# A change to a kernel

A Trainium2 kernel in raw Bass for eight cores. Each change is traced through the code before it is run; then its result is given, and at the end why.

## The reference

~~~python
import numpy as np
import jax
import jax.numpy as jnp
def _softmax(x, axis=-1):
    return jax.nn.softmax(x, axis=axis)
def _gelu(x):
    return jax.nn.gelu(x, approximate=True)
def _silu(x):
    return jax.nn.silu(x)
def _sigmoid(x):
    return jax.nn.sigmoid(x)
def _layernorm(x, axis=-1, eps=1e-5):
    m = jnp.mean(x, axis=axis, keepdims=True)
    v = jnp.var(x, axis=axis, keepdims=True)
    return (x - m) / jnp.sqrt(v + eps)
def _scatter_add(tgt, idx, src, axis=0):
    return tgt.at[idx].add(src)
def _segment_sum(src, seg, n):
    return jax.ops.segment_sum(src, seg, n)
kernel_name = 'mk_seq_preln_d1_jaxref_2048_5c7816'
def setup_inputs(seed: int = 0):
    np.random.seed(seed)
    _w = jnp.asarray
    def _L0_attn_setup():
        import jax, jax.numpy as jnp
        import numpy as np
        B, S, H = (2, 2048, 2048)
        NH, HD = (16, H // 16)
        WINDOW = 1024
        THETA = 10000.0
        EPS = 1e-06
        def rmsnorm(x, w):
            var = jnp.mean(jnp.square(x), axis=-1, keepdims=True)
            return x * jax.lax.rsqrt(var + EPS) * w
        def rope(x, cos, sin):
            d2 = x.shape[-1] // 2
            x1, x2 = (x[..., :d2], x[..., d2:])
            c = cos[None, :, None, :]
            s = sin[None, :, None, :]
            return jnp.concatenate([x1 * c - x2 * s, x2 * c + x1 * s], axis=-1)
        key = jax.random.key(seed)
        k1, k2, k3 = jax.random.split(key, 3)
        sc = 1.0 / np.sqrt(H)
        return {'hidden_states': jax.random.normal(k1, (B, S, H), dtype=jnp.float32), 'Wqkv': jax.random.normal(k2, (H, 3 * H), dtype=jnp.float32) * sc, 'q_norm_w': jnp.ones((H,), dtype=jnp.float32), 'k_norm_w': jnp.ones((H,), dtype=jnp.float32), 'Wo': jax.random.normal(k3, (H, H), dtype=jnp.float32) * sc}
    _L0_attn_in = _L0_attn_setup()
    def _L0_ffn_setup():
        import jax, jax.numpy as jnp
        import numpy as np
        def ternary_quantize(t, threshold, scale):
            return jnp.where(t > threshold, scale, jnp.where(t < -threshold, -scale, 0.0)).astype(t.dtype)
        key = jax.random.key(seed)
        k1, k2, k3 = jax.random.split(key, 3)
        B, S, D = (4, 4096, 2048)
        x = jax.random.normal(k1, (B, S, D), dtype=jnp.float32)
        weight = jax.random.normal(k2, (D, D), dtype=jnp.float32) * 0.02
        rram_variation = jax.random.normal(k3, (D, D), dtype=jnp.float32) * 0.05
        return {'x': x, 'weight': weight, 'rram_variation': rram_variation}
    _L0_ffn_in = _L0_ffn_setup()
    _d = {
        "L0_attn_hidden_states": _L0_attn_in["hidden_states"],
        "L0_attn_Wqkv": _L0_attn_in["Wqkv"],
        "L0_attn_q_norm_w": _L0_attn_in["q_norm_w"],
        "L0_attn_k_norm_w": _L0_attn_in["k_norm_w"],
        "L0_attn_Wo": _L0_attn_in["Wo"],
        "L0_ffn_weight": _L0_ffn_in["weight"],
        "L0_ffn_rram_variation": _L0_ffn_in["rram_variation"],
    }
    _x0 = _d["L0_attn_hidden_states"]
    _d["L0_attn_hidden_states"] = jax.random.normal(jax.random.fold_in(jax.random.key(seed), 1), (1, 8192, 2048), dtype=_x0.dtype)
    del _x0
    return _d
def reference(L0_attn_hidden_states, L0_attn_Wqkv, L0_attn_q_norm_w, L0_attn_k_norm_w, L0_attn_Wo, L0_ffn_weight, L0_ffn_rram_variation):
    def _L0_attn_ref(hidden_states, Wqkv, q_norm_w, k_norm_w, Wo):
        import jax, jax.numpy as jnp
        import numpy as np
        B, S, H = (2, 2048, 2048)
        NH, HD = (16, H // 16)
        WINDOW = 1024
        THETA = 10000.0
        EPS = 1e-06
        def rmsnorm(x, w):
            var = jnp.mean(jnp.square(x), axis=-1, keepdims=True)
            return x * jax.lax.rsqrt(var + EPS) * w
        def rope(x, cos, sin):
            d2 = x.shape[-1] // 2
            x1, x2 = (x[..., :d2], x[..., d2:])
            c = cos[None, :, None, :]
            s = sin[None, :, None, :]
            return jnp.concatenate([x1 * c - x2 * s, x2 * c + x1 * s], axis=-1)
        b, s, h = hidden_states.shape
        qkv = hidden_states @ Wqkv
        q, k, v = jnp.split(qkv, 3, axis=-1)
        q = rmsnorm(q, q_norm_w)
        k = rmsnorm(k, k_norm_w)
        q = q.reshape(b, s, NH, HD)
        k = k.reshape(b, s, NH, HD)
        v = v.reshape(b, s, NH, HD)
        inv_freq = 1.0 / THETA ** (jnp.arange(0, HD, 2, dtype=jnp.float32) / HD)
        freqs = jnp.arange(s, dtype=jnp.float32)[:, None] * inv_freq[None, :]
        cos, sin = (jnp.cos(freqs), jnp.sin(freqs))
        q = rope(q, cos, sin)
        k = rope(k, cos, sin)
        q_idx = jnp.arange(s)[:, None]
        k_idx = jnp.arange(s)[None, :]
        mask = (q_idx >= k_idx) & (q_idx - k_idx <= WINDOW - 1)
        scale = 1.0 / np.sqrt(HD)
        scores = jnp.einsum('bqhd,bkhd->bhqk', q, k) * scale
        scores = jnp.where(mask[None, None, :, :], scores, jnp.float32(-jnp.inf))
        probs = jax.nn.softmax(scores, axis=-1)
        o = jnp.einsum('bhqk,bkhd->bqhd', probs, v).reshape(b, s, h)
        return o @ Wo
    def _L0_ffn_ref(x, weight, rram_variation):
        import jax, jax.numpy as jnp
        import numpy as np
        def ternary_quantize(t, threshold, scale):
            return jnp.where(t > threshold, scale, jnp.where(t < -threshold, -scale, 0.0)).astype(t.dtype)
        TH_X, SC_X = (0.33, 0.5)
        TH_W, SC_W = (0.2, 0.6)
        x_q = ternary_quantize(x, TH_X, SC_X)
        w_q = ternary_quantize(weight, TH_W, SC_W)
        w_rram = w_q + rram_variation
        return jnp.einsum('bsd,od->bso', x_q, w_rram)
    x = L0_attn_hidden_states
    x = x + _L0_attn_ref(_layernorm(x, axis=-1), L0_attn_Wqkv, L0_attn_q_norm_w, L0_attn_k_norm_w, L0_attn_Wo)
    x = x + _L0_ffn_ref(_layernorm(x, axis=-1), L0_ffn_weight, L0_ffn_rram_variation)
    return x
~~~

## The kernel

This version passes the check below. Parts that the changes do not touch are left out, as marked.

~~~python
import numpy as np
import ml_dtypes
import concourse.bass as bass
import concourse.mybir as mybir
from concourse.bass_utils import run_bass_kernel_spmd
F32 = mybir.dt.float32
BF16 = mybir.dt.bfloat16
AF = mybir.ActivationFunctionType
ALU = mybir.AluOpType
bfdt = ml_dtypes.bfloat16
NCORES = 8
S, D = 8192, 2048
NH = 16
NT = 16
NQ = 8
LN_EPS = 1e-5
RMS_EPS = 1e-6
THETA = 10000.0
NEG = -1e30
V0, Q0, K0, V1, V2, V3, END = 0, 16, 48, 112, 128, 144, 160
BLOCKS = ([(8, V0, Q0)] + [(c, Q0 + 8 * c, Q0 + 8 * (c + 1)) for c in range(4)]
          + [(4 + c, K0 + 16 * c, K0 + 16 * (c + 1)) for c in range(4)]
          + [(9, V1, V2), (10, V2, V3), (11, V3, END)])
HEADS = [12, 13, 14, 15, 0, 1, 2, 3, 4, 5, 6, 7, 8, 9, 10, 11]
POS = {h: p for p, h in enumerate(HEADS)}
V_ORDER = [("T", 0), (0, 0), (0, 1), ("T", 1), (1, 0), (1, 1), (0, 2), (1, 2), ("T", 2), (2, 0), (2, 1), (2, 2), (0, 3), (1, 3), (2, 3),
           ("T", 3), ("V", 3), ("T", 4), ("V", 4), ("T", 5)]
for _t in range(6, NT):
    V_ORDER += [("T", _t), ("V", _t - 1)]
V_ORDER += [("V", NT - 1)]
NSTEP = NH * NQ
NPAIR = NSTEP // 2
NFF = 64
NFF_B = 44
NFF_K = 56
FF_LATE = {6: 56, 7: 57, 8: 58, 9: 59, 15: 60, 16: 61, 17: 62, 18: 63}
FF_AT = {}
ROPEQ_AT = {}
def plan():
    slots = [Q0 + 5, Q0 + 7]
    for c in range(1, 4):
        slots += [Q0 + 8 * c + o for o in (1, 3, 5, 7)]
    for p in range(NH):
        ROPEQ_AT[53 + 36 * p // 15] = p
    slots += [49, 51]
    for g in range(53, 96):
        if g not in ROPEQ_AT:
            slots += [g] * (2 if g == 64 else 1)
    slots += list(range(97, 109))
    assert len(slots) == NFF_K and sum(g < 96 for g in slots) == NFF_B
    for u, g in enumerate(slots):
        FF_AT.setdefault(g, []).append(u)
plan()
def build_nc():
    nc = bass.Bass("TRN2", target_bir_lowering=False)
    x_d = nc.dram_tensor("x_all", [NT * 128, D], F32, kind="ExternalInput").ap()
    wqkv_d = nc.dram_tensor("wqkv", [12, 128, 8192], F32, kind="ExternalInput").ap()
    wo_d = nc.dram_tensor("wo", [4, 128, 8192], F32, kind="ExternalInput").ap()
    wfT_d = nc.dram_tensor("wfT", [4, 128, 8192], F32, kind="ExternalInput").ap()
    rrT_d = nc.dram_tensor("rrT", [4, 128, 8192], F32, kind="ExternalInput").ap()
    qkw_d = nc.dram_tensor("qkw", [128, 2 * NH], F32, kind="ExternalInput").ap()
    cos_d = nc.dram_tensor("cosT", [128, 2048], F32, kind="ExternalInput").ap()
    sin_d = nc.dram_tensor("sinT", [128, 2048], F32, kind="ExternalInput").ap()
    role_d = nc.dram_tensor("role", [1, 1], mybir.dt.int32, kind="ExternalInput").ap()
    mask_d = nc.dram_tensor("mask", [128, 1280], BF16, kind="ExternalInput").ap()
    y_d = nc.dram_tensor("y", [NQ * 128, D], F32, kind="ExternalOutput").ap()
    vhbm = nc.dram_tensor("vhbm", [3, 128, 8192], BF16, kind="Internal").ap()
    qhbm = nc.dram_tensor("qhbm", [NH, 128, 1024], BF16, kind="Internal").ap()
    ffhbm = nc.dram_tensor("ffhbm", [4, 128, 8192], BF16, kind="Internal").ap()
    ident_dram = nc.inline_tensor(np.eye(128, dtype=bfdt), name="ident_c")
    ones_dram = nc.inline_tensor(np.ones((128, 128), dtype=bfdt), name="ones_c")
    bias_np = np.tile(np.array([LN_EPS, RMS_EPS, 128.0 * RMS_EPS], dtype=np.float32)[None, :], (128, 1))
    bias_dram = nc.inline_tensor(bias_np, name="bias_c")
    def sb(name, shape, dtype):
        return nc.alloc_sbuf_tensor(name, shape, dtype).ap()
    RA = sb("RA", [128, 32768], BF16)
    RB = sb("RB", [128, 32768], BF16)
    RC = sb("RC", [128, 16384], BF16)
    RW = sb("RW", [128, 16384], BF16)
    stg = sb("stg", [128, 4096], BF16)
    sq = sb("sq", [128, 1024], F32)
    tmp = sb("tmp", [128, 1024], BF16)
    ident = sb("ident", [128, 128], BF16)
    ones = sb("ones", [128, 128], BF16)
    qkw = sb("qkw_s", [128, 2 * NH], F32)
    bias = sb("bias", [128, 3], F32)
    bnst = sb("bnst", [128, 48], F32)
    mv = sb("mv", [128, 4], F32)
    std = sb("std", [128, 2], F32)
    rs = sb("rs", [128, 2], F32)
    nmr = sb("nmr", [128, 2], F32)
# ... lines 92 to 96 left out
    ps = nc.alloc_psum_tensor("ps", [128, 4096], F32).ap()
    psb = ps.bitcast(BF16)
    nc.const_aps.register(F32, LN_EPS, bias[:, 0:1])
    nc.const_aps.register(F32, RMS_EPS, bias[:, 1:2])
    nc.const_aps.register(F32, 128.0 * RMS_EPS, bias[:, 2:3])
    RA32, RB32, RC32, RW32 = (r.bitcast(F32) for r in (RA, RB, RC, RW))
    stg32 = stg.bitcast(F32)
    def xslot(t):
        o = (0, 2048, 4096, 6144, 10240, 12288, 14336)[t % 7]
        return RB32[:, o:o + 2048]
    def xln(t):
        return RB[:, 16384 + 2048 * (t % 2):16384 + 2048 * (t % 2 + 1)]
    def xlnT(d, tok, n):
        return RA[:, 2048 * d + tok:2048 * d + tok + n]
    def rows(region, width, off, stride, n, m):
        return bass.AP(region.tensor, off, [[width, 128], [stride, n], [1, m]])
    def bank(b):
        return ps[:, 512 * b:512 * (b + 1)]
    def bankb(b, n):
        return psb[:, 1024 * b:1024 * b + n]
    def vbank(g):
        return bank({END - 6: 5, END - 5: 6, END - 4: 5, END - 3: 6, END - 2: 7, END - 1: 7}.get(g, g % 3))
    def wslot(b):
        return RW[:, 8192 * (b % 2):8192 * (b % 2 + 1)]
    def kT(h, tok, n):
        return RB[:, 2048 * h + tok:2048 * h + tok + n]
    def qT(p, tok, n):
        return RC[:, 1024 * p + tok:1024 * p + tok + n]
    def vstg(n):
        return stg[:, 512 * (n % 4):512 * (n % 4 + 1)]
    QACC = [3, 4]
    KACC = [6, 7, 3, 4]
    ONESB = [5, 5, 5, 6, 7, 3]
    q_hl = [RB[:, 16384 + 512 * i:16384 + 512 * (i + 1)] for i in range(4)]
    q_root = [RB32[:, 8192 + 512 * i:8192 + 512 * (i + 1)] for i in range(2)]
    q_rawc, q_raws = RB32[:, 9216:10240], RB32[:, 10240:11264]
# ... lines 133 to 138 left out
    def sqs(n):
        return sq[:, 512 * (n % 2):512 * (n % 2 + 1)]
    def fw(k):
        if k < NFF_B // 2:
            return RB32[:, 12288 + 1024 * (k % 2):12288 + 1024 * (k % 2 + 1)]
        return RC32[:, 4096 + 1024 * (k % 2):4096 + 1024 * (k % 2 + 1)]
    def fr(k):
        if k < NFF_B // 2:
            return RB32[:, 14336 + 1024 * (k % 2):14336 + 1024 * (k % 2 + 1)]
        return RC32[:, 6144 + 1024 * (k % 2):6144 + 1024 * (k % 2 + 1)]
    def fo(u):
        if u >= NFF_K:
            return stg[:, 2048 + 512 * (u % 4):2048 + 512 * (u % 4 + 1)]
        return stg[:, 512 * (u % 8):512 * (u % 8 + 1)]
    mask_first, mask_last, mask_all = RW[:, 0:128], RW[:, 128:256], RW[:, 256:1280]
    def sm(n):
        c = 640 + 1152 * (n % 2)
        return RW32[:, c:c + 1152]
    sqb = sq.bitcast(BF16)
    def place(n, l):
        if n % 2 == 0:
            return 8 if l == 4 else l - (l > 4)
        return 0 if l == 4 else l + (l < 4)
    def prob(n):
        if n % 7 == 2:
            return stg[:, 2560:3712]
        if n % 7 == 3:
            return sqb[:, 0:1152]
        o = (5888, 7040, 0, 0, 10752, 11904, 13056)[n % 7]
        return RW[:, o:o + 1152]
    def pT_place(m):
        return (stg, 4096, 0) if m % 2 == 0 else (RW, 16384, 8192)
    def pT_even(m):
        r, w, o = pT_place(m)
        return rows(r, w, o, 256, 8, 128)
    def pT_odd_words(m):
        r, w, o = pT_place(m)
        return rows(stg32 if w == 4096 else RW32, w // 2, (o + 384) // 2, 128, 8, 64)
    def pT_ninth_words(m):
        r, w, o = pT_place(m)
        return rows(stg32 if w == 4096 else RW32, w // 2, (o + 2048) // 2, 192, 2, 64)
    def pT_in(m, u):
        r, w, o = pT_place(m)
        c0, c1 = (0, 128) if u == 0 else (128, 256) if u == 9 else (0, 256)
        return r[:, o + 256 * u + c0:o + 256 * u + c1]
    VBASE = [0, 8192, 24576]
    def vtile(h, t):
        c, o = h // 4, 128 * (h % 4)
        if c == 3:
            return RC[:, 8192 + 512 * t + o:8192 + 512 * t + o + 128]
        return RA[:, VBASE[c] + 512 * t + o:VBASE[c] + 512 * t + o + 128]
    def scores(n):
        return ps[:, 0:1152] if n % 2 == 0 else ps[:, 1408:2560]
    WOB = [24576, 0, 8192, 16384]
    def x2(j, c0, n):
        return RA32[:, 2048 * j + c0:2048 * j + c0 + n]
    def xq(j):
        return stg[:, 2048 * (j % 2):2048 * (j % 2 + 1)]
    def ffw(c, d):
        if c < 2:
            return RW[:, 8192 * c + 512 * d:8192 * c + 512 * (d + 1)]
        return RB[:, 8192 * (c - 2) + 512 * d:8192 * (c - 2) + 512 * (d + 1)]
    def sem(name):
        return nc.alloc_semaphore(name)
    c_in = [sem(f"c_in{i}") for i in range(5)]
    x0_in = [sem(f"x0_in{i}") for i in range(4)]
    x_in = [sem(f"x_in{i}") for i in range(7)]
    ln_bn, ln_aggr, ln_std, ln_rcp, ln_rs, ln_out = (sem(n) for n in ("ln_bn", "ln_aggr", "ln_std", "ln_rcp", "ln_rs", "ln_out"))
    xt6_pe, xt7_pe, xt6_out, xt7_out = (sem(n) for n in ("xt6_pe", "xt7_pe", "xt6_out", "xt7_out"))
    w_in = [[sem(f"w_in{s}{k}") for k in range(4)] for s in range(2)]
    pj_mm, pj_free = sem("pj_mm"), sem("pj_free")
    v0_spill = [sem(f"v0_spill{i}") for i in range(4)]
    v_spill = [sem(f"v_spill{i}") for i in range(4)]
    rms_acc, hl_out, ones_mm, rms_std, tab = (sem(n) for n in ("rms_acc", "hl_out", "ones_mm", "rms_std", "tab"))
    rms_ln = sem("rms_ln")
    qtab_in = [sem("qtab_in0"), sem("qtab_in1")]
    ktab_in = [sem(f"ktab_in{i}") for i in range(4)]
    q_rope, k_rope = sem("q_rope"), sem("k_rope")
# ... lines 217 to 228 left out
        sem(n) for n in ("even_pe", "odd_pe", "ninth_pe", "even_out", "odd_out", "ninth_out", "pv_mm", "o_out"))
# ... lines 230 to 233 left out
        sem(n) for n in ("wo_mm", "x2_out", "l2_bn", "l2_aggr", "l2_std", "l2_thr", "l2_gt", "xq_out"))
# ... lines 235 to 237 left out
    with nc.Block() as block:
        @block.sync
        def _(e):
            e.dma_start(out=bias[:], in_=bias_dram.ap()).then_inc(c_in[0], 16)
            e.dma_start(out=role[:], in_=role_d).then_inc(c_in[4], 16)
            e.dma_start(out=ident[:], in_=ident_dram.ap()).then_inc(c_in[1], 16)
            e.wait_ge(w_in[0][3], 16)
            e.dma_start(out=ones[:], in_=ones_dram.ap()).then_inc(c_in[2], 16)
            e.dma_start(out=qkw[:], in_=qkw_d).then_inc(c_in[3], 16)
            for t in range(NT):
                e.wait_ge(pj_free, t + 1)
                e.dma_start(out=vhbm[0][:, 512 * t:512 * (t + 1)], in_=vstg(t)).then_inc(v0_spill[t % 4], 16)
            def ff_load(k):
                c, i = divmod(k, 8)
                if k >= 2:
                    e.wait_ge(ff_out, 2 * k - 2)
                e.dma_start(out=fw(k), in_=wfT_d[c][:, 1024 * i:1024 * (i + 1)]).then_inc(fw_in[k % 2], 16)
                e.dma_start(out=fr(k), in_=rrT_d[c][:, 1024 * i:1024 * (i + 1)]).then_inc(fr_in[k % 2], 16)
            e.wait_ge(pj_mm, Q0 + 2)
            ff_load(0)
            e.wait_ge(pj_mm, Q0 + 4)
            ff_load(1)
            for g in range(Q0, V1):
                if g == Q0 + 20:
                    e.dma_start(out=q_rawc, in_=cos_d[:, 1024:2048]).then_inc(qtab_in[0], 16)
                    e.dma_start(out=q_raws, in_=sin_d[:, 1024:2048]).then_inc(qtab_in[1], 16)
                for u in FF_AT.get(g, []):
                    if u % 2 and u // 2 + 2 < NFF_K // 2:
                        if u // 2 + 2 == NFF_B // 2:
                            e.wait_ge(q_spill[1], 16 * 8)
                        ff_load(u // 2 + 2)
                    if u % 4 == 3:
                        q = u // 4
                        e.wait_ge(ff_out, u + 1)
                        e.dma_start(out=ffhbm[q // 4][:, 2048 * (q % 4):2048 * (q % 4 + 1)],
                                    in_=stg[:, 2048 * (q % 2):2048 * (q % 2 + 1)]).then_inc(ff_spill[q % 2], 16)
                if g in ROPEQ_AT:
                    p = ROPEQ_AT[g]
# ... lines 276 to 279 left out
            for g in range(V1, V3):
                c, t = 1 + (g - V1) // 16, g % 16
                if g < V1 + 4:
                    s = slice(512 * t, 512 * (t + 1))
                    e.dma_start(out=k_rawc[:, s], in_=cos_d[:, s]).then_inc(ktab_in[t], 16)
                    e.dma_start(out=k_raws[:, s], in_=sin_d[:, s]).then_inc(ktab_in[t], 16)
                e.wait_ge(pj_free, g + 1)
                e.dma_start(out=vhbm[c][:, 512 * t:512 * (t + 1)], in_=vstg(g)).then_inc(v_spill[g % 4], 16)
            e.wait_ge(pj_mm, V3)
            e.dma_start(out=RW[:, 0:1280], in_=mask_d).then_inc(mask_in, 16)
            e.wait_ge(k_rope, 32)
            e.dma_start(out=rows(RC, 16384, 4096, 1024, 4, 1024),
                        in_=bass.AP(qhbm.tensor, 4 * 131072, [[1024, 128], [131072, 4], [1, 1024]])).then_inc(q_back[0], 16)
            e.wait_ge(pj_mm, END)
            for i in range(4):
                e.wait_ge(v0_spill[i], 16 * 4)
                e.wait_ge(v_spill[i], 16 * 8)
            for c, n in ((0, 4), (1, 18)):
                e.wait_ge(pv_mm, n)
                e.dma_start(out=RA[:, VBASE[c]:VBASE[c] + 8192], in_=vhbm[c]).then_inc(v_back[c], 16)
            e.wait_ge(pv_mm, 32)
            e.dma_start(out=rows(RC, 16384, 8192, 1024, 8, 1024),
                        in_=bass.AP(qhbm.tensor, 8 * 131072, [[1024, 128], [131072, 8], [1, 1024]])).then_inc(q_back[1], 16)
            e.wait_ge(pv_mm, 48)
            e.dma_start(out=RA[:, VBASE[2]:VBASE[2] + 8192], in_=vhbm[2]).then_inc(v_back[2], 16)
            for j in (4, 5):
                e.dma_start(out=x2(j, 0, 2048), in_=x_d[1024 + 128 * j:1152 + 128 * j, :]).then_inc(xr_in[j], 16)
            for c, j0 in ((0, 0), (1, 2), (2, 6)):
                e.wait_ge(pv_mm, 64 + 32 * c)
                for j in (j0, j0 + 1):
                    e.dma_start(out=x2(j, 0, 2048), in_=x_d[1024 + 128 * j:1152 + 128 * j, :]).then_inc(xr_in[j], 16)
            for i in range(2):
                e.wait_ge(ff_spill[i], 16 * 7)
# ... lines 313 to 329 left out
        def _(e):
            def w_load(b):
                c, g0, g1 = BLOCKS[b]
                if b >= 2:
                    e.wait_ge(pj_mm, BLOCKS[b - 2][2] + (6 if b == 9 else 0))
                for k in range(4):
                    if b == 10 and k == 3:
                        e.wait_ge(tab, 12)
                        ffl_load(28)
                        ffl_load(29)
                    if (6 <= b <= 8 and k) or b == 10:
                        e.wait_ge(pj_mm, BLOCKS[b - 2][2] + 3 * k + (2 if b == 10 else 0))
                    e.dma_start(out=wslot(b)[:, 2048 * k:2048 * (k + 1)],
                                in_=wqkv_d[c][:, 2048 * k:2048 * (k + 1)]).then_inc(w_in[b % 2][k], 16)
            def x_load(t):
                if t >= 7:
                    e.wait_ge(ln_out, t - 6)
                e.dma_start(out=xslot(t), in_=x_d[128 * t:128 * (t + 1), :]).then_inc(x_in[t % 7], 16)
            for k in range(4):
                e.dma_start(out=xslot(0)[:, 512 * k:512 * (k + 1)],
                            in_=x_d[0:128, 512 * k:512 * (k + 1)]).then_inc(x0_in[k], 16)
            for k in range(4):
                e.dma_start(out=wslot(0)[:, 2048 * k:2048 * (k + 1)],
                            in_=wqkv_d[8][:, 2048 * k:2048 * (k + 1)]).then_inc(w_in[0][k], 16)
                x_load(k + 1)
            for t in range(5, NT):
                x_load(t)
            w_load(1)
            def ffl_load(k):
                c, i = divmod(k, 8)
                e.dma_start(out=fw(k), in_=wfT_d[c][:, 1024 * i:1024 * (i + 1)]).then_inc(fwl_in[k % 2], 16)
                e.dma_start(out=fr(k), in_=rrT_d[c][:, 1024 * i:1024 * (i + 1)]).then_inc(frl_in[k % 2], 16)
            def ffl_store(q):
                e.wait_ge(ff_out, 4 * q + 4)
                e.dma_start(out=ffhbm[q // 4][:, 2048 * (q % 4):2048 * (q % 4 + 1)],
                            in_=stg[:, 2048:4096]).then_inc(ffl_spill[q % 2], 16)
            for b in range(2, 11):
                w_load(b)
# ... lines 368 to 373 left out
            def wo_load(c, k):
                e.dma_start(out=RB[:, WOB[c] + 2048 * k:WOB[c] + 2048 * (k + 1)],
                            in_=wo_d[c][:, 2048 * k:2048 * (k + 1)]).then_inc(wo_in[c], 16)
            for n in range(NSTEP):
                e.wait_ge(p_rcp, n + 1)
                e.tensor_scalar(out=prob(n), in0=prob(n), scalar1=rinv[:, n % 8:n % 8 + 1], scalar2=1.0, op0=ALU.mult,
                                op1=ALU.mult).then_inc(p_out, 1)
                if n >= 36 and n % 32 in (4, 8, 12, 16):
                    c = n // 32 - 1
                    e.wait_ge(s_mm, 32 * (c + 1))
# ... lines 384 to 389 left out
            wo_load(3, 3)
        @block.tensor
        def _(e):
            def w_wait(b, k):
                e.wait_ge(w_in[b % 2][k], 16 * (b // 2 + 1))
            def bank_free(g):
                if g >= 3:
                    e.wait_ge(pj_free, g - 2)
            def v_group(b, g, t):
                if b == 0:
                    e.wait_ge(xt6_out, g + 1)
                    e.wait_ge(xt7_out, g + 1)
                if g < END - 6:
                    bank_free(g)
                elif g == END - 6:
                    e.wait_ge(rms_std, 6)
                elif g in (END - 4, END - 3):
                    e.wait_ge(pj_free, g - 1)
                elif g == END - 1:
                    e.wait_ge(pj_free, g)
                for d in range(16):
                    if t == 0 and d % 4 == 0:
                        w_wait(b, d // 4)
                    m = e.matmul(vbank(g), xlnT(d, 128 * t, 128), wslot(b)[:, 512 * d:512 * (d + 1)],
                                 start=(d == 0), stop=(d == 15))
                m.then_inc(pj_mm, 1)
            def x_transpose(i):
                e.wait_ge(ln_out, i + 1)
                for d in range(16):
                    if d == 0 and i >= 1:
                        e.wait_ge(xt6_out, i)
                    if d == 8 and i >= 1:
                        e.wait_ge(xt7_out, i)
                    m = e.transpose(psb[:, 6144 + 128 * d:6144 + 128 * (d + 1)], xln(i)[:, 128 * d:128 * (d + 1)], ident[:])
                    if d == 7:
                        m.then_inc(xt6_pe, 1)
                m.then_inc(xt7_pe, 1)
            def v_quarter(i, k):
                if k == 0:
                    e.wait_ge(xt6_out, i + 1)
                if k == 2:
                    e.wait_ge(xt7_out, i + 1)
                w_wait(0, k)
                for d in range(4 * k, 4 * k + 4):
                    m = e.matmul(bank(i), xlnT(d, 128 * i, 128), wslot(0)[:, 512 * d:512 * (d + 1)],
                                 start=(d == 0), stop=(d == 15))
                if k == 3:
                    m.then_inc(pj_mm, 1)
            def qk_group(b, g, hh, tok, first):
                bank_free(g)
                for d in range(16):
                    if first and d % 4 == 0:
                        w_wait(b, d // 4)
                    m = e.matmul(bank(g % 3), wslot(b)[:, 512 * d + 128 * hh:512 * d + 128 * (hh + 1)],
                                 xlnT(d, tok, 512), start=(d == 0), stop=(d == 15))
                m.then_inc(pj_mm, 1)
            def sum_rows(n, hl):
                if n == 0:
                    e.wait_ge(c_in[2], 16)
                e.wait_ge(hl_out, 2 * (n + 1))
                if n in (1, 2):
                    e.wait_ge(rms_std, n)
                e.matmul(bank(ONESB[n]), ones[:], hl[0], start=True, stop=False)
                e.matmul(bank(ONESB[n]), ones[:], hl[1], start=False, stop=True).then_inc(ones_mm, 1)
            e.wait_ge(c_in[4], 16)
            has_halo = e.value_load(role[0:1, 0:1])
            def program(halo):
                e.wait_ge(c_in[1], 16)
                for what, t in V_ORDER:
                    if what == "T":
                        x_transpose(t)
                    elif what == "V":
                        v_group(0, t, t)
                    else:
                        v_quarter(what, t)
                for c in range(4):
                    for hh in range(4):
                        for g in range(2):
                            qk_group(1 + c, Q0 + 8 * c + 2 * hh + g, hh, 1024 + 512 * g, hh == 0 and g == 0)
                for c in range(4):
                    for hh in range(4):
                        for g in range(4):
                            n = K0 + 16 * c + 4 * hh + g
                            qk_group(5 + c, n, hh, 512 * g, hh == 0 and g == 0)
                            if n == 49:
                                sum_rows(0, q_hl[0:2])
                            if n == 51:
                                sum_rows(1, q_hl[2:4])
                for c in range(3):
                    for t in range(NT if c < 2 else NT - 4):
                        n = V1 + 16 * c + t
                        v_group(9 + c, n, t)
                        if n in (113, 114):
                            for g in (2 * (n - 113), 2 * (n - 113) + 1):
                                sum_rows(2 + g, k_hl[2 * g:2 * g + 2])
                def q_ap(n):
                    p, j = divmod(n, NQ)
                    return qT(p, 128 * j, 128)
                def s_part(n, base, k0, k1):
                    p, j = divmod(n, NQ)
                    cut = min(max(NQ - j, k0), k1) if not halo else k0
                    masked = [(0, mask_first)] if k0 == 0 and cut == 0 else []
                    if k1 == 9:
                        masked.append((8, mask_last))
# ... lines 494 to 502 left out
                def s_ready(n):
                    p, j = divmod(n, NQ)
                    if j == 0:
                        e.wait_ge(k_rope, 2 * (p + 1))
                    if n == 32:
                        e.wait_ge(q_back[0], 16)
                    if n == 64:
                        e.wait_ge(q_back[1], 16)
                def s_wide(n):
                    if n % 2:
                        s_ready(n)
                    if n % 2 == 0:
                        s_part(n, 0, 0, 4)
                        s_part(n, -128, 5, 9).then_inc(s_mm, 1)
                    else:
                        s_part(n, 1536, 0, 4)
                        s_part(n, 1408, 5, 9)
                def s_last(n):
                    if n % 2 == 0:
                        s_ready(n)
                        s_part(n, 512, 4, 5)
                    else:
                        s_part(n, 896, 4, 5).then_inc(s_mm, 1)
                e.wait_ge(mask_in, 16)
                e.wait_ge(pj_free, END - 6)
                def wo_part(n, p0, p1):
                    j, c = divmod(n, 4)
                    for p in range(p0, p1):
                        h = HEADS[p]
                        m = e.matmul(bank(n % 4), qT(p, 128 * j, 128), RB[:, WOB[c] + 512 * h:WOB[c] + 512 * (h + 1)],
                                     start=(p == 0), stop=(p == NH - 1))
                    if p1 == NH:
                        m.then_inc(wo_mm, 1)
# ... lines 536 to 549 left out
                def t_tile(col, n, l):
                    b = 128 * place(n, l)
                    return e.transpose(psb[:, col:col + 128], prob(n)[:, b:b + 128], ident[:])
                def t_even(m):
                    e.wait_ge(p_out, 2 * m + 1)
                    if m == 0:
                        e.wait_ge(pj_free, END - 3)
                    else:
                        e.wait_ge(ninth_out, m)
                    for l in range(8):
                        mm = t_tile(5120 + 128 * l, 2 * m, l)
                    mm.then_inc(even_pe, 1)
                def t_ninth(m):
                    e.wait_ge(p_out, 2 * m + 2)
                    e.wait_ge(even_out, m + 1)
                    t_tile(5120, 2 * m, 8)
                    t_tile(5248, 2 * m + 1, 8).then_inc(ninth_pe, 1)
                def t_odd(m):
                    if m == 0:
                        e.wait_ge(pj_free, END - 2)
                    else:
                        e.wait_ge(odd_out, m)
                    for l in range(8):
                        mm = t_tile(6144 + 128 * l, 2 * m + 1, l)
                    mm.then_inc(odd_pe, 1)
                def attention():
# ... lines 576 to 579 left out
                    for k in range(NPAIR + 4):
# ... lines 581 to 593 left out
                        if k >= 4:
                            if k == 4:
                                e.wait_ge(pj_free, END)
                            pv_part(k - 4)
                        if 0 <= k - 2 < NPAIR:
# ... lines 599 to 624 left out
                for c in range(4):
                    for j in range(NQ):
# ... lines 627 to 631 left out
                        if 4 <= n < 8:
                            e.wait_ge(x2_out, 25 + n)
                        elif n >= 8:
                            e.wait_ge(y_res, n - 7)
                        for d in range(16):
                            m = e.matmul(bank((n + 4) % 8), qT(d, 128 * j, 128), ffw(c, d), start=(d == 0), stop=(d == 15))
                        m.then_inc(ff_mm, 1)
            with e.If(has_halo == 0):
                program(False)
            with e.Else():
                program(True)
        @block.scalar
        def _(e):
            e.wait_ge(c_in[0], 16)
            def v_evac(g):
                e.wait_ge(pj_mm, g + 1)
                if g < Q0 and g >= 4:
                    e.wait_ge(v0_spill[g % 4], 16 * (g // 4))
                if g == V1:
                    e.wait_ge(ff_spill[0], 16 * 7)
                if V1 + 4 <= g < V3:
                    e.wait_ge(v_spill[g % 4], 16 * ((g - V1) // 4))
                dst = vstg(g) if g < V3 else RC[:, 8192 + 512 * (g - V3):8192 + 512 * (g - V3 + 1)]
                e.copy(dst, vbank(g)).then_inc(pj_free, 1)
            def ln_root(i):
                e.wait_ge(ln_aggr, i + 1)
                e.activation(out=std[:, i % 2:i % 2 + 1], in_=mv[:, 2 * (i % 2) + 1:2 * (i % 2) + 2], func=AF.Sqrt,
                             bias=LN_EPS).then_inc(ln_std, 1)
            def ln_apply(i):
                e.wait_ge(ln_rs, i + 1)
                if i >= 2:
                    e.wait_ge(xt7_pe, i - 1)
                e.activation(out=xln(i), in_=xslot(i), func=AF.Identity, scale=rs[:, i % 2:i % 2 + 1],
                             bias=nmr[:, i % 2:i % 2 + 1]).then_inc(ln_out, 1)
            def xt7_evac(i):
                e.wait_ge(xt7_pe, i + 1)
                e.copy(rows(RA, 32768, 2048 * 8 + 128 * i, 2048, 8, 128), bankb(7, 1024)).then_inc(xt7_out, 1)
            for i in range(NT):
                if 1 <= i <= 4:
                    xt7_evac(i - 1)
                ln_root(i)
                if i >= 5:
                    xt7_evac(i - 1)
                ln_apply(i)
                for g in {3: (0, 1), 4: (2,)}.get(i, (i - 3,) if i >= 6 else ()):
                    v_evac(g)
            xt7_evac(NT - 1)
            for g in range(NT - 3, NT):
                v_evac(g)
            def rms_log(n, dst, scale, b):
                e.wait_ge(ones_mm, n + 1)
                e.activation(out=dst, in_=bank(ONESB[n]), func=AF.Ln, scale=scale, bias=b).then_inc(rms_ln, 1)
            def rms_root(n, dst):
                e.wait_ge(rms_ln, n + 1)
                e.activation(out=dst, in_=dst, func=AF.Exp, scale=-0.5).then_inc(rms_std, 1)
            e.wait_ge(c_in[3], 16)
            for g in range(Q0, V1):
                k = g - Q0
                if g < K0:
                    h, tg = k // 2, k % 2
# ... lines 692 to 702 left out
                if g == K0 + 48:
                    e.wait_ge(ff_out, NFF_B)
                e.activation(out=dst, in_=bank(g % 3), func=AF.Identity, scale=wcol)
                if k >= 2:
                    e.wait_ge(rms_acc, k - 1)
                e.activation(out=sqs(k), in_=bank(g % 3), func=AF.Square).then_inc(pj_free, 1)
                if g == 50:
                    rms_log(0, q_root[0], 1.0 / 16.0, 128.0 * RMS_EPS)
# ... lines 711 to 730 left out
            def p_part(i):
                e.wait_ge(s_max, i + 1)
                if i >= 7 and i % 2:
                    e.wait_ge(ninth_pe, (i - 7) // 2 + 1)
                elif i >= 7:
                    e.wait_ge(odd_pe, (i - 7) // 2 + 1)
                if i >= 8:
                    e.wait_ge(p_rcp, i - 7)
                e.activation(out=prob(i), in_=sm(i), func=AF.Exp, scale=-1.0, bias=negm[:, i % 8:i % 8 + 1],
                             accum_out=rowsum[:, i % 8:i % 8 + 1]).then_inc(p_exp, 1)
# ... lines 741 to 743 left out
            for k in range(NPAIR + 4):
                if k < NPAIR:
                    p_part(2 * k)
                if k < 2:
                    v_evac(END - 4 + 2 * k)
                m = k - 3
                if 0 <= m < NPAIR:
# ... lines 751 to 758 left out
                if k < 2:
                    v_evac(END - 3 + 2 * k)
                if k >= 5 and k % 2:
                    qd = (k - 5) // 2
                    e.wait_ge(pv_mm, 4 * qd + 4)
                    e.copy(qT(qd // 2, 512 * (qd % 2), 512), bank(7)).then_inc(o_out, 1)
            for j in range(NQ):
                e.wait_ge(l2_aggr, j + 1)
                e.activation(out=std[:, j % 2:j % 2 + 1], in_=mv[:, 2 * (j % 2) + 1:2 * (j % 2) + 2], func=AF.Sqrt,
                             bias=LN_EPS).then_inc(l2_std, 1)
        @block.vector
        def _(e):
            def ln_stats(i):
                b0 = 24 * (i % 2)
                if i >= 1:
                    e.wait_ge(x_in[i % 7], 16 * (i // 7 + (i % 7 > 0)))
                for k in range(4):
                    if i == 0:
                        e.wait_ge(x0_in[k], 16)
                    e.bn_stats(out=bnst[:, b0 + 6 * k:b0 + 6 * (k + 1)],
                               in_=xslot(i)[:, 512 * k:512 * (k + 1)]).then_inc(ln_bn, 1)
                e.wait_ge(ln_bn, 4 * (i + 1))
                if i >= 2:
                    e.wait_ge(ln_rs, i - 1)
                e.bn_aggr(out=mv[:, 2 * (i % 2):2 * (i % 2) + 2], in_=bnst[:, b0:b0 + 24]).then_inc(ln_aggr, 1)
            def ln_scales(i):
                r, m = rs[:, i % 2:i % 2 + 1], mv[:, 2 * (i % 2):2 * (i % 2) + 1]
                e.wait_ge(ln_std, i + 1)
                if i >= 2:
                    e.wait_ge(ln_out, i - 1)
                e.reciprocal(r, std[:, i % 2:i % 2 + 1]).then_inc(ln_rcp, 1)
                e.wait_ge(ln_rcp, i + 1)
                e.scalar_tensor_tensor(nmr[:, i % 2:i % 2 + 1], m, -1.0, r, ALU.mult, ALU.mult).then_inc(ln_rs, 1)
            def xt6_evac(i):
                e.wait_ge(xt6_pe, i + 1)
                e.tensor_copy(out=rows(RA, 32768, 128 * i, 2048, 8, 128), in_=bankb(6, 1024)).then_inc(xt6_out, 1)
            for i in range(NT):
                if 1 <= i <= 4:
                    xt6_evac(i - 1)
                ln_stats(i)
                if i >= 5:
                    xt6_evac(i - 1)
                ln_scales(i)
            xt6_evac(NT - 1)
            def ff_unit(u):
                k, c = u // 2, slice(512 * (u % 2), 512 * (u % 2 + 1))
                late = u >= NFF_K
                t = sq.bitcast(BF16) if late else tmp
                if late:
                    e.wait_ge(fwl_in[k % 2], 16 * ((u - NFF_K) // 4 + 1))
                else:
                    e.wait_ge(fw_in[k % 2], 16 * (k // 2 + 1))
                if u >= 1:
                    e.wait_ge(ff_out, u)
                e.tensor_single_scalar(t[:, 0:512], fw(k)[:, c], 0.2, ALU.is_gt).then_inc(ff_gt, 1)
                e.wait_ge(ff_gt, u + 1)
                e.scalar_tensor_tensor(t[:, 512:1024], fw(k)[:, c], -0.2, t[:, 0:512], ALU.is_lt, ALU.subtract).then_inc(ff_lt, 1)
                if late:
                    e.wait_ge(frl_in[k % 2], 16 * ((u - NFF_K) // 4 + 1))
                else:
                    e.wait_ge(fr_in[k % 2], 16 * (k // 2 + 1))
                e.wait_ge(ff_lt, u + 1)
                if u == 0:
                    for i in range(4):
                        e.wait_ge(v0_spill[i], 16 * 4)
                if u == NFF_K:
                    e.wait_ge(ff_spill[1], 16 * 7)
                elif u == NFF_K + 4:
                    e.wait_ge(ffl_spill[0], 16)
                elif u % 4 == 0 and u >= 8:
                    e.wait_ge(ff_spill[u // 4 % 2], 16 * (u // 8))
                e.scalar_tensor_tensor(fo(u), fr(k)[:, c], 1.0 / 0.6, t[:, 512:1024], ALU.mult, ALU.subtract).then_inc(ff_out, 1)
            def split(n, acc, hl):
                e.tensor_copy(out=hl[0], in_=bank(acc)).then_inc(hl_out, 1)
                e.wait_ge(hl_out, 2 * n + 1)
                e.tensor_sub(hl[1], bank(acc), hl[0]).then_inc(hl_out, 1)
            def tables(n, r, rawc, raws, cosr, sinr):
                e.wait_ge(rms_std, n + 1)
                e.tensor_mul(cosr, rawc, r).then_inc(tab, 1)
                e.tensor_mul(sinr, raws, r).then_inc(tab, 1)
            def rope(k, z, cosr, sinr, done):
                e.tensor_mul(tmp[64:128, :], z[0:64, :], sinr[0:64, :]).then_inc(rope_t, 1)
                e.tensor_mul(tmp[0:64, :], z[64:128, :], sinr[64:128, :]).then_inc(rope_t, 1)
                e.wait_ge(rope_t, 2 * k + 2)
                e.tensor_mul(z, z, cosr).then_inc(rope_m, 1)
                e.wait_ge(rope_m, k + 1)
                e.tensor_add(z, z, tmp[:]).then_inc(done, 1)
            nrope = nff = 0
            for g in range(Q0, V1):
                k = g - Q0
                acc = bank(QACC[k % 2]) if g < K0 else bank(KACC[(g - K0) % 4])
                if g == K0:
                    e.wait_ge(rms_acc, 32)
                    split(0, QACC[0], q_hl[0:2])
                    split(1, QACC[1], q_hl[2:4])
                    e.wait_ge(hl_out, 4)
                e.wait_ge(pj_free, g + 1)
                if k < 2 or 0 <= g - K0 < 4:
                    e.tensor_copy(out=acc, in_=sqs(k)).then_inc(rms_acc, 1)
# ... lines 858 to 880 left out
            def k_table(n):
                c = slice(512 * n, 512 * (n + 1))
                e.wait_ge(ktab_in[n], 32)
                tables(2 + n, k_root[n], k_rawc[:, c], k_raws[:, c], k_cos[:, c], k_sin[:, c])
# ... lines 885 to 905 left out
            def s_part(i):
                e.wait_ge(s_mm, i + 1)
                if i >= 2:
                    e.wait_ge(p_exp, i - 1)
                e.tensor_scalar(out=sm(i), in0=scores(i), scalar1=-1.0, scalar2=None, op0=ALU.mult, op1=ALU.min,
                                accum_out=negm[:, i % 8:i % 8 + 1]).then_inc(s_max, 1)
# ... lines 912 to 930 left out
            for j in range(NQ):
                b0 = 24 * (j % 2)
                e.wait_ge(xr_in[j], 16)
                for c in range(4):
                    n = 4 * j + c
                    e.wait_ge(wo_mm, n + 1)
                    e.tensor_add(x2(j, 512 * c, 512), bank(n % 4), x2(j, 512 * c, 512)).then_inc(x2_out, 1)
                    e.wait_ge(x2_out, n + 1)
                    e.bn_stats(out=bnst[:, b0 + 6 * c:b0 + 6 * (c + 1)], in_=x2(j, 512 * c, 512)).then_inc(l2_bn, 1)
# ... lines 940 to 964 left out
_NC_CACHE = {}
def kernel(L0_attn_hidden_states, L0_attn_Wqkv, L0_attn_q_norm_w, L0_attn_k_norm_w,
           L0_attn_Wo, L0_ffn_weight, L0_ffn_rram_variation):
    X = np.ascontiguousarray(np.asarray(L0_attn_hidden_states, dtype=np.float32)
                             .reshape(S, D))
    def blocks(w):
        n = w.shape[1] // 512
        return np.ascontiguousarray(w.reshape(16, 128, n, 512).transpose(2, 1, 0, 3).reshape(n, 128, 8192))
# ... lines 973 to 1013 left out
~~~

## The check

Each version is built for the chip and then run in the instruction-level simulator with its race detector on. The run must end, and the outputs must be finite and agree with the reference within bounds. A version can fail by a data race, a semaphore race, a deadlock, NaN or inf, wrong values, a read of memory that it has not written, or a refusal by the build. The simulator fills memory that was never written with NaN and refuses most reads of bytes that still belong to an earlier tile.

## Change 1, to the kernel above

~~~diff
--- before.py
+++ after.py
@@ -23,11 +23,10 @@
           + [(9, V1, V2), (10, V2, V3), (11, V3, END)])
 HEADS = [12, 13, 14, 15, 0, 1, 2, 3, 4, 5, 6, 7, 8, 9, 10, 11]
 POS = {h: p for p, h in enumerate(HEADS)}
-V_ORDER = [("T", 0), (0, 0), (0, 1), ("T", 1), (1, 0), (1, 1), (0, 2), (1, 2), ("T", 2), (2, 0), (2, 1), (2, 2), (0, 3), (1, 3), (2, 3),
-           ("T", 3), ("V", 3), ("T", 4), ("V", 4), ("T", 5)]
-for _t in range(6, NT):
-    V_ORDER += [("T", _t), ("V", _t - 1)]
-V_ORDER += [("V", NT - 1)]
+V_ORDER = [("T", 0), ("T", 1), ("T", 2), (0, 0), (1, 0), (2, 0), ("T", 3), (0, 1), (1, 1), (2, 1), (3, 0), (3, 1),
+           ("T", 4), (0, 2), (1, 2), (4, 0), (4, 1), (2, 2), (3, 2), ("T", 5), (4, 2), (0, 3), (1, 3), (2, 3), (3, 3), (4, 3)]
+for _t in range(5, NT):
+    V_ORDER += ([("T", _t + 1)] if _t + 1 < NT else []) + [(_t, _k) for _k in range(4)]
 NSTEP = NH * NQ
 NPAIR = NSTEP // 2
 NFF = 64
@@ -115,6 +114,8 @@
     def bankb(b, n):
         return psb[:, 1024 * b:1024 * b + n]
     def vbank(g):
+        if 3 <= g <= 5:
+            return bank(g)
         return bank({END - 6: 5, END - 5: 6, END - 4: 5, END - 3: 6, END - 2: 7, END - 1: 7}.get(g, g % 3))
     def wslot(b):
         return RW[:, 8192 * (b % 2):8192 * (b % 2 + 1)]
@@ -123,7 +124,8 @@
     def qT(p, tok, n):
         return RC[:, 1024 * p + tok:1024 * p + tok + n]
     def vstg(n):
-        return stg[:, 512 * (n % 4):512 * (n % 4 + 1)]
+        i = n % 8 if n < Q0 else n % 4
+        return stg[:, 512 * i:512 * (i + 1)]
     QACC = [3, 4]
     KACC = [6, 7, 3, 4]
     ONESB = [5, 5, 5, 6, 7, 3]
@@ -201,13 +203,13 @@
     def sem(name):
         return nc.alloc_semaphore(name)
     c_in = [sem(f"c_in{i}") for i in range(5)]
-    x0_in = [sem(f"x0_in{i}") for i in range(4)]
+    x0_in = [sem(f"x0_in{i}") for i in range(2)]
     x_in = [sem(f"x_in{i}") for i in range(7)]
     ln_bn, ln_aggr, ln_std, ln_rcp, ln_rs, ln_out = (sem(n) for n in ("ln_bn", "ln_aggr", "ln_std", "ln_rcp", "ln_rs", "ln_out"))
     xt6_pe, xt7_pe, xt6_out, xt7_out = (sem(n) for n in ("xt6_pe", "xt7_pe", "xt6_out", "xt7_out"))
     w_in = [[sem(f"w_in{s}{k}") for k in range(4)] for s in range(2)]
     pj_mm, pj_free = sem("pj_mm"), sem("pj_free")
-    v0_spill = [sem(f"v0_spill{i}") for i in range(4)]
+    v0_spill = [sem(f"v0_spill{i}") for i in range(8)]
     v_spill = [sem(f"v_spill{i}") for i in range(4)]
     rms_acc, hl_out, ones_mm, rms_std, tab = (sem(n) for n in ("rms_acc", "hl_out", "ones_mm", "rms_std", "tab"))
     rms_ln = sem("rms_ln")
@@ -246,7 +248,7 @@
             e.dma_start(out=qkw[:], in_=qkw_d).then_inc(c_in[3], 16)
             for t in range(NT):
                 e.wait_ge(pj_free, t + 1)
-                e.dma_start(out=vhbm[0][:, 512 * t:512 * (t + 1)], in_=vstg(t)).then_inc(v0_spill[t % 4], 16)
+                e.dma_start(out=vhbm[0][:, 512 * t:512 * (t + 1)], in_=vstg(t)).then_inc(v0_spill[t % 8], 16)
             def ff_load(k):
                 c, i = divmod(k, 8)
                 if k >= 2:
@@ -291,8 +293,9 @@
             e.dma_start(out=rows(RC, 16384, 4096, 1024, 4, 1024),
                         in_=bass.AP(qhbm.tensor, 4 * 131072, [[1024, 128], [131072, 4], [1, 1024]])).then_inc(q_back[0], 16)
             e.wait_ge(pj_mm, END)
+            for i in range(8):
+                e.wait_ge(v0_spill[i], 16 * 2)
             for i in range(4):
-                e.wait_ge(v0_spill[i], 16 * 4)
                 e.wait_ge(v_spill[i], 16 * 8)
             for c, n in ((0, 4), (1, 18)):
                 e.wait_ge(pv_mm, n)
@@ -345,14 +348,17 @@
                 if t >= 7:
                     e.wait_ge(ln_out, t - 6)
                 e.dma_start(out=xslot(t), in_=x_d[128 * t:128 * (t + 1), :]).then_inc(x_in[t % 7], 16)
+            for k in range(2):
+                e.dma_start(out=xslot(0)[:, 1024 * k:1024 * (k + 1)],
+                            in_=x_d[0:128, 1024 * k:1024 * (k + 1)]).then_inc(x0_in[k], 16)
+            for t in range(1, 5):
+                x_load(t)
             for k in range(4):
-                e.dma_start(out=xslot(0)[:, 512 * k:512 * (k + 1)],
-                            in_=x_d[0:128, 512 * k:512 * (k + 1)]).then_inc(x0_in[k], 16)
-            for k in range(4):
+                if k == 3:
+                    x_load(5)
                 e.dma_start(out=wslot(0)[:, 2048 * k:2048 * (k + 1)],
                             in_=wqkv_d[8][:, 2048 * k:2048 * (k + 1)]).then_inc(w_in[0][k], 16)
-                x_load(k + 1)
-            for t in range(5, NT):
+            for t in range(6, NT):
                 x_load(t)
             w_load(1)
             def ffl_load(k):
@@ -396,9 +402,6 @@
                 if g >= 3:
                     e.wait_ge(pj_free, g - 2)
             def v_group(b, g, t):
-                if b == 0:
-                    e.wait_ge(xt6_out, g + 1)
-                    e.wait_ge(xt7_out, g + 1)
                 if g < END - 6:
                     bank_free(g)
                 elif g == END - 6:
@@ -430,8 +433,10 @@
                 if k == 2:
                     e.wait_ge(xt7_out, i + 1)
                 w_wait(0, k)
+                if i >= 6 and k == 0:
+                    e.wait_ge(pj_free, i - 5 if i < 9 else i - 2)
                 for d in range(4 * k, 4 * k + 4):
-                    m = e.matmul(bank(i), xlnT(d, 128 * i, 128), wslot(0)[:, 512 * d:512 * (d + 1)],
+                    m = e.matmul(vbank(i), xlnT(d, 128 * i, 128), wslot(0)[:, 512 * d:512 * (d + 1)],
                                  start=(d == 0), stop=(d == 15))
                 if k == 3:
                     m.then_inc(pj_mm, 1)
@@ -458,8 +463,6 @@
                 for what, t in V_ORDER:
                     if what == "T":
                         x_transpose(t)
-                    elif what == "V":
-                        v_group(0, t, t)
                     else:
                         v_quarter(what, t)
                 for c in range(4):
@@ -643,10 +646,11 @@
         @block.scalar
         def _(e):
             e.wait_ge(c_in[0], 16)
+            e.activation(out=std[:, 1:2], in_=bias[:, 0:1], func=AF.Sqrt, bias=LN_EPS)
             def v_evac(g):
                 e.wait_ge(pj_mm, g + 1)
-                if g < Q0 and g >= 4:
-                    e.wait_ge(v0_spill[g % 4], 16 * (g // 4))
+                if 8 <= g < Q0:
+                    e.wait_ge(v0_spill[g % 8], 16)
                 if g == V1:
                     e.wait_ge(ff_spill[0], 16 * 7)
                 if V1 + 4 <= g < V3:
@@ -666,18 +670,30 @@
             def xt7_evac(i):
                 e.wait_ge(xt7_pe, i + 1)
                 e.copy(rows(RA, 32768, 2048 * 8 + 128 * i, 2048, 8, 128), bankb(7, 1024)).then_inc(xt7_out, 1)
-            for i in range(NT):
-                if 1 <= i <= 4:
+            for i in range(5):
+                ln_root(i)
+                ln_apply(i)
+                if i >= 1:
                     xt7_evac(i - 1)
-                ln_root(i)
-                if i >= 5:
+            xt7_evac(4)
+            ln_root(5)
+            ln_apply(5)
+            xt7_evac(5)
+            ln_root(6)
+            v_evac(0)
+            for i in range(6, NT):
+                ln_apply(i)
+                if i >= 7:
                     xt7_evac(i - 1)
-                ln_apply(i)
-                for g in {3: (0, 1), 4: (2,)}.get(i, (i - 3,) if i >= 6 else ()):
+                for g in {6: (1,), 7: (2, 3), 8: (4, 5)}.get(i, ()):
+                    v_evac(g)
+                if i + 1 < NT:
+                    ln_root(i + 1)
+                for g in {6: (), 7: (), 8: (6,)}.get(i, (i - 2,)):
                     v_evac(g)
             xt7_evac(NT - 1)
-            for g in range(NT - 3, NT):
-                v_evac(g)
+            v_evac(NT - 2)
+            v_evac(NT - 1)
             def rms_log(n, dst, scale, b):
                 e.wait_ge(ones_mm, n + 1)
                 e.activation(out=dst, in_=bank(ONESB[n]), func=AF.Ln, scale=scale, bias=b).then_inc(rms_ln, 1)
@@ -773,8 +789,8 @@
                 if i >= 1:
                     e.wait_ge(x_in[i % 7], 16 * (i // 7 + (i % 7 > 0)))
                 for k in range(4):
-                    if i == 0:
-                        e.wait_ge(x0_in[k], 16)
+                    if i == 0 and k % 2 == 0:
+                        e.wait_ge(x0_in[k // 2], 16)
                     e.bn_stats(out=bnst[:, b0 + 6 * k:b0 + 6 * (k + 1)],
                                in_=xslot(i)[:, 512 * k:512 * (k + 1)]).then_inc(ln_bn, 1)
                 e.wait_ge(ln_bn, 4 * (i + 1))
@@ -792,13 +808,22 @@
             def xt6_evac(i):
                 e.wait_ge(xt6_pe, i + 1)
                 e.tensor_copy(out=rows(RA, 32768, 128 * i, 2048, 8, 128), in_=bankb(6, 1024)).then_inc(xt6_out, 1)
-            for i in range(NT):
-                if 1 <= i <= 4:
+            for i in range(5):
+                ln_stats(i)
+                ln_scales(i)
+                if i >= 1:
                     xt6_evac(i - 1)
-                ln_stats(i)
-                if i >= 5:
+            xt6_evac(4)
+            ln_stats(5)
+            ln_scales(5)
+            ln_stats(6)
+            xt6_evac(5)
+            for i in range(6, NT):
+                ln_scales(i)
+                if i + 1 < NT:
+                    ln_stats(i + 1)
+                if i >= 7:
                     xt6_evac(i - 1)
-                ln_scales(i)
             xt6_evac(NT - 1)
             def ff_unit(u):
                 k, c = u // 2, slice(512 * (u % 2), 512 * (u % 2 + 1))
@@ -819,8 +844,8 @@
                     e.wait_ge(fr_in[k % 2], 16 * (k // 2 + 1))
                 e.wait_ge(ff_lt, u + 1)
                 if u == 0:
-                    for i in range(4):
-                        e.wait_ge(v0_spill[i], 16 * 4)
+                    for i in range(8):
+                        e.wait_ge(v0_spill[i], 16 * 2)
                 if u == NFF_K:
                     e.wait_ge(ff_spill[1], 16 * 7)
                 elif u == NFF_K + 4:
~~~

### Trace

1. Inventory, in diff order.
 - `V_ORDER`: prologue now quarters only, with T0–T2 first and, from group 5 on, T(t+1) ahead of group t.
 - `vbank`: groups 3–5 move to banks 3–5.
 - `vstg`: eight slots below `Q0`, four from there on.
 - Semaphores: `x0_in` 4→2, `v0_spill` 4→8; the sync spill uses `t % 8`, its final wait becomes 8×32.
 - gpsimd loads: x0 in two halves, x1–x4 before weights, x5 before weight piece 3.
 - PE: `v_group` loses its `b == 0` waits; `v_quarter` gains a `pj_free` wait and `vbank(i)`; the "V" branch goes.
 - ACT: an extra Sqrt into `std[:, 1:2]`, a new spill wait, a new prologue order.
 - DVE: `x0_in` waits at k 0 and 2, a new prologue order, `ff_unit(0)` waits on eight spills at 32.

2. PE order by hand: T0 T1 T2 (0,0)(1,0)(2,0) T3 (0,1)(1,1)(2,1)(3,0)(3,1) T4 (0,2)(1,2)(4,0)(4,1)(2,2)(3,2) T5 (4,2)(0,3)(1,3)(2,3)(3,3)(4,3), then T6 (5,0..3), T7 (6,0..3), up to T15 (14,·) and (15,·). Every group has quarters 0,1,2,3 in that order. `pj_mm` rises only at k == 3, in order 0,1,2,3,4,5,…, so `v_evac(g)` with `pj_mm >= g + 1` names the right group.

3. Do open accumulation groups share a bank? Groups 0–4 are open together in banks 0–4; 5 takes bank 5; transposes write `psb` columns 6144–8191, banks 6 and 7. The Trainium skill's PSUM page says a `first_mm` clears the bits of its own 2 KiB bank on the written quadrants, so neither another group's start nor a transpose disturbs these sums.

4. Is a bank reused before it is emptied? `i - 5 if i < 9 else i - 2`: group 6 (bank 0) waits for 1, so group 0 is out; 7 for 2; 8 for 3; 9 (bank 0) for 7, so group 6 is out; 15 (bank 0) for 13, so group 12 is out. The first Q group, 16 in bank 1, waits `pj_free >= 14`, which covers 13. DVE writes `QACC` bank 3 only after `pj_free >= 17`, beyond the evacuations of banks 3, 4 and 5. Closed by the counts, since ACT alone increments `pj_free` in this phase.

5. Removed `v_group` waits: do quarters replace them? k 0 waits `xt6_out >= i + 1` and reads d 0–3; k 1 reads d 4–7 later on the same engine; k 2 waits `xt7_out >= i + 1` for d 8–15. Each quarter calls `w_wait(0, k)`. Group 15 has waited for 16 on both, so the Q groups read complete `RA`. The remaining `v_group` calls have b 9–11 and never used the removed branch.

6. Can ACT, DVE and PE block each other? First trips: ACT does root0, apply0, root1, apply1, xt7_evac(0), root2, apply2, xt7_evac(1). DVE does stats0, scales0, stats1, scales1, xt6_evac(0). T0 needs only `ln_out >= 1`; T1 needs `ln_out >= 2` and evacuation 0 on both engines, available. `scales3` needs root3, behind xt7_evac(1), hence T1, hence xt6_evac(0), already earlier on DVE.

7. The change of pattern: ACT does xt7_evac(4), root5, apply5, xt7_evac(5), root6, v_evac(0), apply6, v_evac(1), root7. DVE does xt6_evac(4), stats5, scales5, stats6, xt6_evac(5), scales6, stats7, scales7. T5 needs `ln_out >= 6` and five evacuations, all behind it; v_evac(0) needs (0,3), which follows T5 and (4,2), whose `xt7_out >= 5` stands. `scales7` needs root7, behind v_evac(1), which needs nothing further from DVE.

8. Middle trip i = 9: ACT apply9, xt7_evac(8), root10, v_evac(7). T8 follows (6,3) and needs `xt6_out >= 8`, given by xt6_evac(7) in DVE's trip 8; DVE's scales10 comes later. Group 7 needs `pj_free >= 2`. Last trip: apply15, xt7_evac(14), v_evac(13), xt7_evac(15), v_evac(14), v_evac(15). T15 precedes group 14 and needs fifteen evacuations; group 15 needs `pj_free >= 13`, met by v_evac(12). Evacuations list 0; 1; 2,3; 4,5,6; 7…13; 14, 15: sixteen. No cycle.

9. Do statistics buffers survive stats running ahead? `bn_stats(7)` rewrites the `bnst` half read by aggregation 5; scales5 waited `ln_std >= 6`, which follows it. `bn_aggr(7)` rewrites `mv` half 1 after `ln_rs >= 6`, so scales5 is complete. `ln_root(7)` rewrites `std[1]` after `ln_aggr >= 8`, which follows that same wait. `rs` and `nmr` keep the wait `ln_out >= i - 1`; `xln(i)` keeps `xt7_pe >= i - 1`.

10. Added Sqrt: its input is `bias[:, 0:1]`, loaded before `c_in[0]` reaches 16. Its output has no increment; can it collide with ln_root(1) or the reciprocal? ln_root(0) follows it on ACT, whose queue the Trainium skill's PSUM page calls strict FIFO. ln_std(0) leads to scales0 and `ln_rs >= 1`, which apply0 awaits before ln_root(1). The reciprocal of tile 1 awaits `ln_std >= 2`. The value is never consumed.

11. Staging: eight slots of 512 fill `stg` exactly, 4096. Groups 0–7 are first uses; `v_evac(8)` waits `v0_spill[0] >= 16`. The second spill into that semaphore waits for `pj_free >= 9`, after the evacuation, so two transfers never share it in flight. The sync spill of t 0 waits for `w_in[0][3]`, whose load gpsimd issues after x5 with no dependency on the spill. Each semaphore ends at 32; `ff_unit(0)`, which starts overwriting `stg`, waits for all eight at 32. Slots of groups 112–143 still use `% 4`, matching `v_spill`.

12. Loads: x5 and x6 use fresh slots and do not wait; x7 waits `ln_out >= 1`, after both readers of slot 0. x0's halves are 1024 columns; k 0 waits half 0, k 2 waits half 1, covering 512-column reads. `x_in` counts per slot are unchanged. `w_load(2)` waits `pj_mm >= 16`, so slot 0's readers are done.

13. The net growth is two semaphores; the full count is not printable because some declarations are left out. The attention lines left out call `v_group` with b 11, which never used the removed branch.

14. No fault remains. The riskiest access is the write of group 9 into bank 0; `e.wait_ge(pj_free, i - 5 if i < 9 else i - 2)` closes it with 7. The staging reuse at group 8 is closed by `v0_spill[g % 8]` at 16. The forecast is that the run ends with matching values.

Verdict before the run: it passes the check (chance of passing: 91 in 100).

### Result

The version passed the check. It also gave the right result on a Trainium2 chip.

## Why change 1 passed

A near version gave wrong values:

~~~text
output 0 (1, 8192, 2048): relative error 6.008e-02 (under 2e-2 is asked for); farthest at (0, 3417, 468): 0.8968018889427185 for 0.1199195384979248
~~~

From that version to this one (the hunks that bear on the fault; 7 others are left out):

~~~diff
--- before.py
+++ after.py
@@ -118,4 +115,6 @@
         return psb[:, 1024 * b:1024 * b + n]
     def vbank(g):
+        if 3 <= g <= 5:
+            return bank(g)
         return bank({END - 6: 5, END - 5: 6, END - 4: 5, END - 3: 6, END - 2: 7, END - 1: 7}.get(g, g % 3))
     def wslot(b):
@@ -438,8 +434,8 @@
                     e.wait_ge(xt7_out, i + 1)
                 w_wait(0, k)
-                if i >= 5 and k == 0:
-                    bank_free(i)
+                if i >= 6 and k == 0:
+                    e.wait_ge(pj_free, i - 5 if i < 9 else i - 2)
                 for d in range(4 * k, 4 * k + 4):
-                    m = e.matmul(bank(i) if i < 5 else vbank(i), xlnT(d, 128 * i, 128), wslot(0)[:, 512 * d:512 * (d + 1)],
+                    m = e.matmul(vbank(i), xlnT(d, 128 * i, 128), wslot(0)[:, 512 * d:512 * (d + 1)],
                                  start=(d == 0), stop=(d == 15))
                 if k == 3:
~~~

The easiest break is between the bank a prologue group accumulates in and the bank its evacuation reads. Groups 3 and 4 stay open beside 0 to 2, so they need banks of their own. The passing version gives both sides one map: `m = e.matmul(vbank(i), ...` writes, `e.copy(dst, vbank(g))` reads, and `if 3 <= g <= 5: return bank(g)` sends 3, 4 and 5 to banks 3, 4 and 5.

The near version wrote `bank(i) if i < 5 else vbank(i)`, while its `vbank` lacked that branch. Groups 3 and 4 landed in banks 3 and 4, but `v_evac(3)` and `v_evac(4)` copied banks 0 and 1, where groups 0 and 1 still lay. `bank_free` makes group 6 wait for `pj_free` 4 and group 7 for 5, so those reads were ordered and the data finite. V tiles 3 and 4 of that weight block became copies of tiles 0 and 1. That fits the message, a relative error of 6.008e-02 with no race or NaN. The message names no tile, so the link rests on the code.

The deciding rule comes from the code: a semaphore count orders an evacuation but does not choose its bank. Reuse also holds: group 6 waits for 1, group 9 for 7.

The trace in hindsight. The forecast was right. Steps 3 and 4 decided it: separate banks for groups 0 to 5, and reuse waits of 1, 2, 3 and then 7, which recount correctly. Step 2 matched counts to groups ("names the right group"), but no step set the bank in `v_evac` beside the bank in `v_quarter`, the point where the near version failed; step 14 named group 9's write instead. Steps 6 to 8 recount correctly: sixteen evacuations and no cycle. The result settles the left-out declarations and the attention lines mentioned in step 13, as far as this run exercises them; the chip run also gave the right result.

To carry over. When a change moves some accumulation groups to other PSUM banks, compare the bank expression of the matmul with that of the evacuation for each moved group, because correct semaphore counts do not show that the right bank is read.
